# A change to a kernel

A Trainium2 kernel in raw Bass. Each change is traced through the code before it is run; then its result is given, and at the end why.

## The inputs

From the reference program:

~~~python
kernel_name = 'mk_adaln_ffn_d4_seqx_r8_fb1cd3'
~~~

The reference program's inputs, by name, type and shape:

~~~text
x: float32 [4, 256, 256]
fside_BxSxS_0: float32 [4, 256, 256]
cond_512: float32 [4, 64]
L0_cond_w: float32 [256]
L0_cond_u: float32 [256]
L0_ffn_w_gate: float32 [1024, 256]
L0_ffn_w_up: float32 [1024, 256]
L0_ffn_w_down: float32 [256, 1024]
L1_cond_w: float32 [256]
L1_cond_u: float32 [256]
L1_ffn_rw1: float32 [256, 128]
L1_ffn_rw2: float32 [128, 8]
L1_ffn_w1: float32 [8, 256, 1024]
L1_ffn_b1: float32 [8, 1024]
L1_ffn_w2: float32 [8, 1024, 256]
L1_ffn_b2: float32 [8, 256]
L2_cond_w: float32 [256]
L2_cond_u: float32 [256]
L2_ffn_wq_gate: int32 [704, 256]
L2_ffn_s_gate: float32 [704]
L2_ffn_wq_up: int32 [704, 256]
L2_ffn_s_up: float32 [704]
L2_ffn_wq_down: int32 [256, 704]
L2_ffn_s_down: float32 [256]
L3_cond_w: float32 [256]
L3_cond_u: float32 [256]
L3_ffn_ln_w: float32 [256]
L3_ffn_ln_b: float32 [256]
L3_ffn_W1: float32 [1024, 256]
L3_ffn_b1: float32 [1024]
L3_ffn_W2: float32 [256, 1024]
L3_ffn_b2: float32 [256]
~~~

## The kernel

This version passes the check below. Parts that the changes do not touch are left out, as marked.

~~~python
from contextlib import ExitStack
import concourse.bass as bass
from concourse import mybir
P = 128
ALU = mybir.AluOpType
ACT = mybir.ActivationFunctionType
F32 = mybir.dt.float32
BF16 = mybir.dt.bfloat16
I32 = mybir.dt.int32
U32 = mybir.dt.uint32
AX = mybir.AxisListType
MAGIC = 1.5 * 2.0 ** 23
def bass_adaln_ffn_stack(nc: bass.Bass, A, out: bass.AP):
    B, S, C = A["x_bsc"].shape[0], 256, 256
    NT = B * S
    T = NT // P
    KC = C // P
    L = 4
    H0 = 1024
    HC0 = H0 // P
    E = A["moe_w1"].shape[0]
    HI = A["moe_w1"].shape[2]
    IC = HI // P
    HC2 = A["q_gateT"].shape[1] // P
    HQ = HC2 * P
    H3 = 1024
    HC3 = H3 // P
    NB = C // 32
    RING = 3
    TILES = (2 * NT + E) // P + E
    with ExitStack() as ctx:
        def sb(name, shape, dt=F32):
            return ctx.enter_context(nc.sbuf_tensor(name, shape, dt))
# ... lines 34 to 36 left out
        v = sb("v", [P, KC, NT])
        ek = sb("ek", [P, KC, NT])
# ... lines 39 to 51 stand in the diff
        small = sb("small", [P, 1200])
        wu = sb("wu", [P, 2, L, KC])
        ew = sb("ew", [P, L, KC])
        cond = sb("cond", [P, B, A["cond"].shape[1]])
# ... lines 56 to 61 stand in the diff
        ps = [ctx.enter_context(nc.psum_tensor(f"bank{i}", [P, 512], F32)) for i in range(8)]
        wgu = big[:, 0:4096].rearrange("p (m k h) -> p m k h", m=2, k=KC)
# ... lines 64 to 68 left out
        q2 = [big[:, 14336:14848].bitcast(BF16), yT[:, 0, 0:512].bitcast(BF16)]
        q2T = [w.bitcast(BF16).rearrange("p (c t) -> p c t", c=HC0) for w in (big[:, 14848:15360], yT[:, 1, 512:1024])]
# ... lines 71 to 79 stand in the diff
        EW = B1_AT + HI
        hT = yT[:].rearrange("p k t -> p (k t)")[:, 0:HI].rearrange("p (c t) -> p c t", c=IC)
# ... lines 82 to 108 stand in the diff
        ss = small[:, 0:8]
        amax = small[:, 8:16]
        r_ = small[:, 16:24]
# ... lines 112 to 119 left out
        cb = sb("cb", [2 * E, C])
# ... lines 121 to 132 left out
        top = small[:, 576:592].rearrange("p (k t) -> p k t", k=2)
# ... lines 134 to 150 left out
        ex3 = small[:, 864:1120].rearrange("p (k n) -> p k n", k=4)
# ... lines 152 to 157 left out
        sgu = small[:, 848:860].rearrange("p (m c) -> p m c", m=2)
        st3 = small[:, 1120:1168].rearrange("p (t s) -> p t s", t=T)
        mv3 = small[:, 1168:1184].rearrange("p (t s) -> p t s", t=T)
        pexp = small[:, 1184:1192]
        hrT = db
        NAMES = """zeroed zero_fill ld_v ld_small ld_w ld_w3 ld_cb r1_tr y1_ready y1_tr cum_ready pos_ready
# ... lines 164 to 168 left out
            silu_ready z_ready sq2 amax2 rms2_in rms2_pow scale2 q2_magic q2_ready q2_tr q2T_ready
# ... lines 170 to 177 stand in the diff
        ld_yr = [sem(f"ld_yr_{i}") for i in range(T)]
# ... lines 179 to 190 stand in the diff
                dve.wait_ge(yg_stored[j % 2], 16 * (j // 2))
            ve.tensor_copy(yo[:, j % 2], ps[7][:, 0:C]).then_inc(s["yo_ready"], 1)
        def add_down(dve, ve, i):
# ... lines 194 to 205 stand in the diff
                bank = ps[b][:].bitcast(BF16)
                for j in range(8):
                    if b < 2:
                        src = w3q[:, 0, j * C + b * P:j * C + (b + 1) * P]
                    else:
                        c, k = 4 * (b - 2) + j // 2, j % 2
# ... lines 212 to 230 stand in the diff
            sp.dma_start(cond[:], A["cond"].unsqueeze(0).to_broadcast([P, B, A["cond"].shape[1]])).then_inc(s["ld_small"], 16)
            sp.dma_start(wu[:], A["wu_cols"]).then_inc(s["ld_small"], 16)
            sp.dma_start(sgu, A["s_gu"]).then_inc(s["ld_small"], 16)
            sp.dma_start(yT[:], A["xT"].rearrange("(k p) t -> p k t", p=P)).then_inc(s["ld_xt"], 16)
            for m, n in enumerate(("gateT", "upT")):
                sp.dma_start(wgu[:, m], A[n].rearrange("(k p) h -> p k h", p=P)).then_inc(s["ld_wgu"], 16)
            sp.dma_start(wd, A["downT"].rearrange("(c p) n -> p c n", p=P)).then_inc(s["ld_wd"], 16)
            sp.dma_start(x[:], A["x_bsc"].rearrange("b (s p) c -> p (b s) c", p=P)).then_inc(s["ld_x"], 16)
# ... lines 239 to 245 left out
            for e in range(E):
                if e == RING:
                    sp.wait_ge(s["table_ready"], 1)
                if e >= RING:
                    last = sp.value_load(table[0:1, 2 * TILES + e - RING:2 * TILES + e - RING + 1], min_val=1, max_val=TILES)
                    sp.wait_ge(s["ps2_ready"], last)
                at = (e % RING) * EW
                sp.dma_start(big[:, at:at + W2_AT].rearrange("p (k i) -> p k i", k=KC),
                             A["moe_w1"][e].rearrange("(k p) i -> p k i", p=P)).then_inc(s["ld_w"], 16)
                sp.dma_start(big[:, at + W2_AT:at + B1_AT].rearrange("p (c n) -> p c n", c=IC),
# ... lines 256 to 274 stand in the diff
                sp.dma_start(out_v[:, i], x[:, i]).then_inc(s["stored"], 16)
            sp.wait_ge(s["stored"], 16 * T)
        @block.gpsimd
        def _(pool):
            gp = nc.gpsimd
            steps = [0]
            def link(ins):
                steps[0] += 1
                ins.then_inc(s["pool_step"], 1)
                pool.wait_ge(s["pool_step"], steps[0])
# ... lines 285 to 298 left out
            gp.memset(reset.rearrange("p (e t) -> p e t", t=T)[:, :, 0:1], 0.0).then_inc(s["iota_done"], 1)
# ... lines 300 to 305 stand in the diff
                gp.tensor_tensor(ekv[:, k], ek[:, k], v[:, k], ALU.mult).then_inc(s["ekv_ready"], 1)
# ... lines 307 to 324 left out
            def power(i, src_sem, n, dst, src, dst_sem):
                pool.wait_ge(src_sem, n)
                gp.tensor_tensor(dst, src, pexp[:, 0:dst.shape[1]], ALU.pow).then_inc(dst_sem, 1)
# ... lines 328 to 350 left out
            for n in range(5, 2 * L):
# ... lines 352 to 357 stand in the diff
                half = ex_w[m][:, 1].unsqueeze(2).to_broadcast([P, 64, 32])
                link(gp.tensor_tensor(w3v, w3v, half, ALU.add))
                gp.tensor_tensor(w3q[:, m].rearrange("p (n j) -> p n j", j=32), w3v, half, ALU.subtract).then_inc(s["w3q"], 1)
            for b in range(2):
                pool.wait_ge(yg_stored[b], 16 * (TILES // 2))
            pool.wait_ge(s["crow_ready"], 1)
            pool.wait_ge(s["ratio_ready"], 2 * L)
            gp.indirect_dma_start(out=cb[0:E, :], out_offset=None, in_=YG,
                                  in_offset=bass.IndirectOffsetOnAxis(ap=crow_i[0:E, :], axis=0)).then_inc(s["ld_cb"], 16)
            for i in range(T):
                for k in range(2):
# ... lines 369 to 375 stand in the diff
            steps = [0]
            def link(ins):
                steps[0] += 1
                ins.then_inc(s["act_step"], 1)
                act.wait_ge(s["act_step"], steps[0])
# ... lines 381 to 399 left out
            for m in range(3):
                src = wgu[:, m] if m < 2 else wd
                dst = wgu_t[:, m] if m < 2 else wd_t
# ... lines 403 to 409 left out
            for m in range(3):
# ... lines 411 to 413 left out
                dst = wgu_t[:, m] if m < 2 else wd_t
# ... lines 415 to 477 left out
            def copy_xT(j):
# ... lines 479 to 481 left out
                sc.activation(ygT[:, j % 2].rearrange("p k t -> p (k t)"), ps[0][:, 0:C], ACT.Copy).then_inc(s["xt_copy"], 1)
            def store_yo(j):
                act.wait_ge(s["yo_ready"], j + 1)
                act.dma_start(YG[j * P:(j + 1) * P, :], yo[:, j % 2]).then_inc(yg_stored[j % 2], 16)
# ... lines 486 to 492 stand in the diff
                    act.wait_ge(s["hb_ready"], 2 * j + h + 1)
                    sc.activation(h1[:, h * 512:(h + 1) * 512], h1[:, h * 512:(h + 1) * 512], ACT.Gelu).then_inc(s["h1_ready"], 1)
# ... lines 495 to 497 left out
                    store_yo(j - 1)
# ... lines 499 to 529 stand in the diff
            steps = [0]
            def link(ins):
                steps[0] += 1
                ins.then_inc(s["dve_step"], 1)
                dve.wait_ge(s["dve_step"], steps[0])
# ... lines 535 to 627 left out
            for i in range(T):
                dve.wait_ge(s["stat_sq"], 2 * (i // 2) + 2)
                ve.tensor_reduce(amax[:, i:i + 1], ps[i // 2][:, (i % 2) * C:(i % 2 + 1) * C], AX.X, ALU.max,
                                 apply_absolute_value=True).then_inc(s["stat_max"], 1)
# ... lines 632 to 652 left out
            for q in range(T // 2 + 1):
                c = slice(2 * q, 2 * q + 2)
                if q < T // 2:
# ... lines 656 to 661 left out
                    for i in (2 * q, 2 * q + 1):
                        dve.wait_ge(s["z_ready"], 2 * i + 2)
                        ve.tensor_reduce(amax[:, i:i + 1], z[:, i % 4], AX.X, ALU.max,
                                         apply_absolute_value=True).then_inc(s["amax2"], 1)
# ... lines 666 to 757 left out
            def block_scales(n=64, ex3=ex3):
                link(ve.tensor_scalar(ex3[:, 0, 0:n].bitcast(I32), ex3[:, 0, 0:n].bitcast(I32), 0x7F800000, None, ALU.bitwise_and))
                link(ve.tensor_scalar(ex3[:, 0, 0:n], ex3[:, 0, 0:n], 2.0 ** -120, None, ALU.max))
                ve.tensor_scalar(ex3[:, 1, 0:n], ex3[:, 0, 0:n], MAGIC / 64.0, None, ALU.mult)
                return ve.tensor_scalar(ex3[:, 2, 0:n], ex3[:, 0, 0:n], 127.0 / 64.0, None, ALU.mult)
# ... lines 763 to 766 left out
            for j in range(TILES):
# ... lines 768 to 774 left out
                elif 19 <= j < 23:
                    m = (j - 19) // 2
                    w3v = w3nat[m].rearrange("p (n j) -> p n j", j=32)
                    if j == 19:
                        dve.wait_ge(s["ld_w3"], 32)
                    if j % 2:
                        link(ve.tensor_reduce(ex_w[m][:, 0], w3v, AX.X, ALU.max, apply_absolute_value=True))
                        link(block_scales(64, ex_w[m]))
# ... lines 783 to 866 stand in the diff
            pe.wait_ge(s["wabs"], 1)
            pe.wait_ge(s["consts"], 1)
            te.matmul(ps[7][:, 0:3], onesf[:], wsum, start=True, stop=True).then_inc(s["wabs_sum"], 1)
# ... lines 870 to 895 left out
            for q in range(T // 2 + 1):
# ... lines 897 to 899 left out
                if q >= 1:
# ... lines 901 to 908 left out
                    for i in (2 * q - 2, 2 * q - 1):
# ... lines 910 to 912 left out
# ... lines 913 to 924 stand in the diff
                        ins = te.transpose(ps[bank + i // 2][:, (i % 2) * C + k * P:(i % 2) * C + (k + 1) * P],
                                           ratio[:, l % 2, k, tile_cols(i)], identf[:])
                    if i % 2:
                        ins.then_inc(dst_sem, 1)
            pe.wait_ge(s["ratio_ready"], 4)
# ... lines 930 to 1000 left out
            transpose_w3(pe, te)
# ... lines 1002 to 1059 stand in the diff
    from concourse.bass_utils import run_bass_kernel_spmd as run
    a = {k: np.asarray(w) for k, w in inputs.items()}
    B, S, C = a["x"].shape
# ... lines 1063 to 1066 left out
    hq = -(-a["L2_ffn_s_gate"].shape[0] // 128) * 128
# ... lines 1068 to 1096 left out
    A = {n[3:]: nc.dram_tensor(n, w.shape, mybir.dt.from_np(w.dtype), kind="ExternalInput").ap()
# ... lines 1098 to 1102 left out
~~~

## The check

Each version is built for the chip and then run in the instruction-level simulator with its race detector on. The run must end, and the outputs must be finite and agree with the reference within bounds. A version can fail by a data race, a semaphore race, a deadlock, NaN or inf, wrong values, a read of memory that it has not written, or a refusal by the build. The simulator fills memory that was never written with NaN and refuses most reads of bytes that still belong to an earlier tile. The race detector takes semaphore waits and drains, with what follows from them, as order. Queue order serves between TensorE's matmuls and transposes, except in the row-tile case below; on another engine it does not order a compute instruction's write after an earlier compute instruction's read, whatever the distance. It also counts as data races, when nothing orders them, two engines on one PSUM bank and 32-partition quadrant, reads included; two matmuls from different row tiles of one tiling mode into one bank and quadrant; and two Pool instructions in which different Q7 cores both read or both write the same 16 partitions, the cores being counted from each operand's start partition. A wait on an engine's compute instruction covers its earlier compute instructions. Most reads of SBUF or PSUM bytes last written under another tensor's name are refused, padding included.

## Change 1, to the kernel above

~~~diff
--- before.py
+++ after.py
@@ -39,13 +39,10 @@
         ekv = sb("ekv", [P, KC, NT])
         g = sb("g", [P, 2, KC, NT])
         y1 = sb("y1", [P, T, C])
-        nf = sb("nf", [P, NT])
-        nb = sb("nb", [P, NT])
-        df = sb("df", [P, NT])
-        db = sb("db", [P, NT])
-        gv = sb("gv", [P, NT])
-        decay = sb("decay", [P, NT + 1])
-        template = sb("template", [P, NT + 1])
+        scr = sb("scr", [P, 7360])
+        nf, nb, df, db, gv = (scr[:, i * NT:(i + 1) * NT] for i in range(5))
+        decay = scr[:, 5 * NT:6 * NT + 1]
+        template = scr[:, 6 * NT + 8:7 * NT + 9]
         ratio = sb("ratio", [P, 2, KC, NT])
         yT = sb("yT", [P, KC, NT])
         big = sb("big", [P, 16384])
@@ -56,6 +53,7 @@
         tf = sb("tf", [P, 4, B])
         identf = sb("identf", [P, P])
         identb = sb("identb", [P, P], BF16)
+        pick = sb("pick", [P, P], BF16)
         onesf = sb("onesf", [P, P])
         magic = sb("magic", [P, 2])
         w3T = sb("w3T", [P, 2, KC * H3], BF16)
@@ -71,9 +69,9 @@
         q0 = yT[:, 0].bitcast(BF16).rearrange("p (t c) -> p t c", t=T)
         squares = yT[:, 1, 0:512].bitcast(BF16)
         POOL_SUMS = (2, 3, 5, 6, 7)
-        gvs = [big[:, 15360:16384] if n == 1 else gv[:] for n in range(2 * L)]
+        gvs = [big[:, 15360:16384] if n == 1 else gv for n in range(2 * L)]
         inv_at = lambda n: yT[:, 0] if n == 4 else inv0[n % 2]
-        den = [df[:], nf[:]]
+        den = [df, nf]
         inv0 = [y1[:, 4 * k:4 * k + 4].rearrange("p t c -> p (t c)") for k in range(2)]
         silu0 = big[:, 15360:16384].rearrange("p (b n) -> p b n", b=2)
         W2_AT, B1_AT = KC * HI, KC * HI + IC * C
@@ -82,27 +80,29 @@
         h1 = yT[:].rearrange("p k t -> p (k t)")[:, HI:2 * HI]
         gcT = big[0:2 * E, RING * EW:RING * EW + NT]
         yr = [y1[:], g[:, 0].rearrange("p k (a c) -> p (k a) c", c=C)]
-        qgu = big[:, 0:2 * KC * HQ].rearrange("p (m k h) -> p m k h", m=2, k=KC)
-        qd = big[:, 3072:3072 + HC2 * C].rearrange("p (c n) -> p c n", c=HC2)
-        h2T = big[:, 4608:4608 + HC2 * NT].rearrange("p (c t) -> p c t", c=HC2)
-        silu2 = big[:, 10752:11776].rearrange("p (b n) -> p b n", b=2)
-        sdrow = big[:, 11776:12032]
-        lnw = big[:, 12032:12288]
-        lnb = big[:, 12288:12544]
-        b1row = big[0:1, 12544:13568]
-        b2row = big[0:1, 13568:13824]
-        y3 = big[:, 0:2048].rearrange("p (t c) -> p t c", t=T)
-        xh = big[:, 2048:4096].rearrange("p (t c) -> p t c", t=T)
-        res = big[:, 4096:5120].bitcast(BF16).rearrange("p (t c) -> p t c", t=T)
-        hb = big[:, 5120:6144].bitcast(BF16).rearrange("p (t c) -> p t c", t=T)
-        hq = big[:, 6144:7168].bitcast(BF16).rearrange("p (t c) -> p t c", t=T)
-        hqT = big[:, 7168:8192].bitcast(BF16).rearrange("p (k t) -> p k t", k=KC)
-        a3 = big[:, 8192:9216].bitcast(BF16).rearrange("p (b n) -> p b n", b=2)
-        gl3 = big[:, 9216:10240].bitcast(BF16).rearrange("p (b n) -> p b n", b=2)
-        m3 = df
-        q3 = big[:, 10240:10752].bitcast(BF16)
-        q3T = big[:, 10752:11776].bitcast(BF16).rearrange("p (b c t) -> p b c t", b=2, c=HC3)
-        o3 = big[:, 13824:14080]
+        qgu = scr[:, 0:3072].rearrange("p (m k h) -> p m k h", m=2, k=KC)
+        qd = scr[:, 3072:4608].rearrange("p (c n) -> p c n", c=HC2)
+        sdrow = scr[:, 4608:4864]
+        lnw = scr[:, 4864:5120]
+        brf = scr[:, 5120:6400]
+        lnb = scr[:, 6400:6656]
+        br = scr[:, 6656:7296].bitcast(BF16)
+        G = T // 2
+        h2T = [big[:, 1536 * j:1536 * (j + 1)].rearrange("p (c t) -> p c t", c=HC2) for j in range(2)]
+        silu2 = [big[:, 3072 + 256 * j:3328 + 256 * j] for j in range(3)]
+        y3 = [big[:, 3840 + 512 * j:4352 + 512 * j] for j in range(2)]
+        res = big[:, 4864:5888].bitcast(BF16).rearrange("p (t c) -> p t c", t=T)
+        xh = big[:, 5888:6400].rearrange("p (t c) -> p t c", t=2)
+        hb = big[:, 6400:6656].bitcast(BF16).rearrange("p (t c) -> p t c", t=2)
+        hq = [big[:, 6656 + 256 * j:6912 + 256 * j].bitcast(BF16).rearrange("p (t c) -> p t c", t=2) for j in range(2)]
+        hqT = [big[:, 7168 + 256 * j:7424 + 256 * j].bitcast(BF16).rearrange("p (k t) -> p k t", k=KC) for j in range(2)]
+        a3 = [big[:, 7680 + 512 * j:8192 + 512 * j].bitcast(BF16) for j in range(2)]
+        gl3 = [big[:, 8704 + 512 * j:9216 + 512 * j].bitcast(BF16) for j in range(2)]
+        m3 = big[:, 9728:10752]
+        q3 = [big[:, 10752 + 512 * j:11264 + 512 * j].bitcast(BF16) for j in range(2)]
+        q3T = [big[:, 11776 + 512 * j:12288 + 512 * j].bitcast(BF16).rearrange("p (c t) -> p c t", c=HC3) for j in range(2)]
+        ob = [big[:, 12800 + 128 * j:12928 + 128 * j].bitcast(BF16) for j in range(2)]
+        ob2 = big[:, 13056:13184].bitcast(BF16)
         w3nat = [ek[:].rearrange("p k t -> p (k t)"), ekv[:].rearrange("p k t -> p (k t)")]
         w3q = v[:].rearrange("p k t -> p (k t)").bitcast(BF16).rearrange("p (m n) -> p m n", m=2)
         r3t = g[:, 1].rearrange("p k t -> p (k t)").rearrange("p (t c) -> p t c", t=T)
@@ -170,8 +170,8 @@
             down_ready x_l0 xt_tr sig1 yT_ready rh_ready rh_gelu logits lg_shift lg_exp masks_ready counts
             gate_ready gcT_tr gcT_ready ps1_ready ps2_ready x_l1 bias_ready l1_done clamped2 w3amax w3exp
             w3q w3t w3_copy l2_int xt2_tr sig2 y2T_ready gu2_ready silu2_ready h2_ready down2 x_l2 scaled2
-            r3_tr r3_copy sig3 y3_ready var3 pow3 ln3 hq3 hq3_tr hq3T u3_ready a3_ready g3_ready q3_ready
-            q3_add q3_addin q3_tr q3T_ready d3_ready o3_ready x_done stored""".split()
+            r3_tr r3_copy sig3 y3_ready var3 pow3 hq3 hq3_tr hq3T u3_ready a3_ready g3_ready q3_ready
+            q3_tr q3T_ready d3_ready ob_ready x_done stored w3_copy2 r3_copy2 bias_added l3_rows br_ready""".split()
         s = {n: sem(n) for n in NAMES}
         ld_xg = [sem(f"ld_xg_{i}") for i in range(3)]
         yg_stored = [sem(f"yg_stored_{i}") for i in range(2)]
@@ -179,12 +179,6 @@
         block = ctx.enter_context(nc.Block())
         def tile_cols(i):
             return slice(i * P, (i + 1) * P)
-        def copy_q3T(act, sc, i):
-            act.wait_ge(s["q3_tr"], i + 1)
-            if i >= 2:
-                act.wait_ge(s["d3_ready"], i - 1)
-            sc.activation(q3T[:, i % 2], ps[4 + i % 2][:].bitcast(BF16).rearrange("p (c t) -> p c t", c=HC3),
-                          ACT.Copy).then_inc(s["q3T_ready"], 1)
         def copy_yo(dve, ve, j):
             dve.wait_ge(s["ps2_ready"], j + 1)
             if j >= 2:
@@ -194,12 +188,6 @@
             dve.wait_ge(s["down_ready"], i + 1)
             ve.scalar_tensor_tensor(x[:, i], ps[2 + i % 2][:, 0:C], fx[:, 1, i:i + 1], x[:, i],
                                     ALU.mult, ALU.add).then_inc(s["x_l0"], 1)
-        def finish_tile(dve, ve, link, i):
-            dve.wait_ge(s["d3_ready"], i + 1)
-            ob = o3.bitcast(BF16)
-            link(ve.tensor_copy(ob[:, 0:C], ps[6 + i % 2][:, 0:C]))
-            link(ve.tensor_tensor(ob[:, C:2 * C], ob[:, 0:C], res[:, i], ALU.add))
-            ve.tensor_tensor(x[:, i], x[:, i], ob[:, C:2 * C], ALU.add).then_inc(s["x_done"], 1)
         def transpose_w3(pe, te):
             pe.wait_ge(s["w3q"], 2)
             for b in range(4):
@@ -212,19 +200,6 @@
                         src = w3q[:, 1, k * H3 + c * P:k * H3 + (c + 1) * P]
                     ins = te.transpose(bank[:, j * P:(j + 1) * P], src, identb[:])
                 ins.then_inc(s["w3t"], 1)
-        def down3(pe, te, i):
-            pe.wait_ge(s["q3_ready"], i + 1)
-            if i >= 2:
-                pe.wait_ge(s["q3T_ready"], i - 1)
-            for c in range(HC3):
-                ins = te.transpose(ps[4 + i % 2][:].bitcast(BF16)[:, c * P:(c + 1) * P], q3[:, c * P:(c + 1) * P], identb[:])
-            ins.then_inc(s["q3_tr"], 1)
-            pe.wait_ge(s["q3T_ready"], i + 1)
-            if i >= 2:
-                pe.wait_ge(s["x_done"], i - 1)
-            for c in range(HC3):
-                te.matmul(ps[6 + i % 2][:, 0:C], q3T[:, i % 2, c], w3T[:, 1, c * C:(c + 1) * C], start=(c == 0), stop=False)
-            te.matmul(ps[6 + i % 2][:, 0:C], onesf[0:1, :], b2row, start=False, stop=True).then_inc(s["d3_ready"], 1)
         @block.sync
         def _(sp):
             sp.dma_start(v[:], A["kT"].rearrange("(k p) t -> p k t", p=P)).then_inc(s["ld_v"], 16)
@@ -256,19 +231,6 @@
                              A["moe_w2"][e].rearrange("(c p) n -> p c n", p=P)).then_inc(s["ld_w"], 16)
                 sp.dma_start(big[:, at + B1_AT:at + EW], A["moe_b1"][e:e + 1].to_broadcast([P, HI])).then_inc(s["ld_w"], 16)
                 sp.wait_ge(s["ld_w"], 48 * (e + 1))
-            sp.wait_ge(s["ratio_ready"], 2 * L)
-            sp.dma_start(w3nat[0].rearrange("p (c k) -> p c k", c=HC3),
-                         A["w3a"].rearrange("(c p) k -> p c k", p=P)).then_inc(s["ld_w3"], 16)
-            sp.dma_start(w3nat[1].rearrange("p (c k) -> p c k", c=KC),
-                         A["w3b"].rearrange("(c p) k -> p c k", p=P)).then_inc(s["ld_w3"], 16)
-            sp.wait_ge(s["ps2_ready"], TILES)
-            for m, n in enumerate(("q_gateT", "q_upT")):
-                sp.dma_start(qgu[:, m].bitcast(I32), A[n].rearrange("(k p) h -> p k h", p=P)).then_inc(s["ld_l2"], 16)
-            sp.dma_start(qd.bitcast(I32), A["q_downT"].rearrange("(c p) n -> p c n", p=P)).then_inc(s["ld_l2"], 16)
-            for dst, n in ((sdrow, "s_down"), (lnw, "ln_w"), (lnb, "ln_b")):
-                sp.dma_start(dst, A[n].unsqueeze(0).to_broadcast([P, C])).then_inc(s["ld_l3rows"], 16)
-            sp.dma_start(b1row, A["b3a"].unsqueeze(0)).then_inc(s["ld_l3rows"], 16)
-            sp.dma_start(b2row, A["b3b"].unsqueeze(0)).then_inc(s["ld_l3rows"], 16)
             out_v = out.rearrange("b (s p) c -> p (b s) c", p=P)
             for i in range(T):
                 sp.wait_ge(s["x_done"], i + 1)
@@ -300,6 +262,10 @@
             link(gp.affine_select(out=identf[:], in_=identf[:], compare_op=ALU.not_equal, fill=1.0, base=0,
                                   pattern=[[-1, P]], channel_multiplier=1))
             gp.tensor_copy(identb[:], identf[:]).then_inc(s["consts"], 1)
+            gp.memset(pick[:], 0.0)
+            for row in (0, 64, 96):
+                ins = gp.memset(pick[row:row + 1, :], 1.0)
+            link(ins)
             pool.wait_ge(s["ld_v"], 16)
             for k in range(KC):
                 pool.wait_ge(s["ek_ready"], k + 1)
@@ -352,6 +318,12 @@
                 make_g(n)
                 sum_den(n)
                 sum_num(n)
+            pool.wait_ge(s["ld_l3rows"], 16 * 5)
+            link(gp.tensor_copy(br, brf))
+            link(gp.tensor_tensor(brf[64:P], brf[64:P], br[64:P], ALU.subtract))
+            link(gp.tensor_copy(br[64:P], brf[64:P]))
+            link(gp.tensor_tensor(brf[96:P], brf[96:P], br[96:P], ALU.subtract))
+            gp.tensor_copy(br[96:P], brf[96:P]).then_inc(s["br_ready"], 1)
             for m in range(2):
                 pool.wait_ge(s["w3exp"], m + 1)
                 w3v = w3nat[m].rearrange("p (n j) -> p n j", j=32)
@@ -369,7 +341,8 @@
                     gp.indirect_dma_start(out=yr[k][:, i], out_offset=None, in_=YG,
                                           in_offset=bass.IndirectOffsetOnAxis(ap=posi[:, k, i:i + 1], axis=0))\
                       .then_inc(ld_yr[i], 16)
-            power(0, s["var3"], 1, r_, ss, s["pow3"])
+            for p in range(G):
+                power(p, s["var3"], p + 1, r_[:, 2 * p:2 * p + 2], ss[:, 2 * p:2 * p + 2], s["pow3"])
         @block.scalar
         def _(act):
             sc = nc.scalar
@@ -486,7 +459,26 @@
             for j in range(3):
                 load_xg(j)
             copy_xT(0)
+            def load_w3():
+                act.wait_ge(s["ratio_ready"], 2 * L)
+                act.dma_start(w3nat[0].rearrange("p (c k) -> p c k", c=HC3),
+                              A["w3a"].rearrange("(c p) k -> p c k", p=P)).then_inc(s["ld_w3"], 16)
+                act.dma_start(w3nat[1].rearrange("p (c k) -> p c k", c=KC),
+                              A["w3b"].rearrange("(c p) k -> p c k", p=P)).then_inc(s["ld_w3"], 16)
+            def load_l2():
+                for m, n in enumerate(("q_gateT", "q_upT")):
+                    act.dma_start(qgu[:, m].bitcast(I32), A[n].rearrange("(k p) h -> p k h", p=P)).then_inc(s["ld_l2"], 16)
+                act.dma_start(qd.bitcast(I32), A["q_downT"].rearrange("(c p) n -> p c n", p=P)).then_inc(s["ld_l2"], 16)
+            def load_rows():
+                for dst, n in ((sdrow, "s_down"), (lnw, "ln_w"), (lnb, "ln_b"), (brf[:, 0:H3], "b3a"), (brf[:, H3:H3 + C], "b3b")):
+                    act.dma_start(dst, A[n].unsqueeze(0).to_broadcast([P, A[n].shape[0]])).then_inc(s["ld_l3rows"], 16)
             for j in range(TILES):
+                if j == 18:
+                    load_w3()
+                elif j == 19:
+                    load_rows()
+                elif j == 20:
+                    load_l2()
                 if j + 1 < TILES:
                     copy_xT(j + 1)
                 for h in range(2):
@@ -499,31 +491,83 @@
                 act.wait_ge(s["hT_tr"], 2 * j + 1)
                 sc.activation(hT[:, 0:4], ps[5][:].rearrange("p (c t) -> p c t", c=4), ACT.Copy).then_inc(s["hT_copy"], 1)
             store_yo(TILES - 1)
-            for n in range(4):
-                act.wait_ge(s["xt2_tr"], n + 1)
-                sc.activation(yT[:, n % 2, (n // 2) * 512:(n // 2 + 1) * 512], ps[(4, 5, 0, 1)[n]][:], ACT.Sigmoid).then_inc(s["sig2"], 1)
-            for n in range(2 * HC2):
-                c = n % HC2
+            for b in range(2, 4):
+                act.wait_ge(s["w3t"], b + 1)
+                sc.activation(w3T[:, 1, (b - 2) * 1024:(b - 1) * 1024], ps[b][:].bitcast(BF16), ACT.Copy).then_inc(s["w3_copy2"], 1)
+            for b in range(2, 4):
+                act.wait_ge(s["r3_tr"], b + 1)
+                sc.activation(r3t[:, 2 * b:2 * b + 2].rearrange("p t c -> p (t c)"), ps[4 + b][:], ACT.Copy).then_inc(s["r3_copy2"], 1)
+            def sigmoid_l2(p):
+                act.wait_ge(s["xt2_tr"], p + 1)
+                sc.activation(yT[:, :, 256 * p:256 * (p + 1)], ps[7 * p % 3][:].rearrange("p (k t) -> p k t", k=KC),
+                              ACT.Sigmoid).then_inc(s["sig2"], 1)
+            def sigmoid_l3(p):
+                act.wait_ge(s["x_l2"], p + 1)
+                if p >= 2:
+                    act.wait_ge(s["y3_ready"], p - 1)
+                sc.activation(y3[p % 2], x[:, 2 * p:2 * p + 2].rearrange("p t c -> p (t c)"), ACT.Sigmoid).then_inc(s["sig3"], 1)
+            def silu_l2(p, c):
+                n = HC2 * p + c
                 act.wait_ge(s["gu2_ready"], n + 1)
-                if n >= 2:
-                    act.wait_ge(s["h2_ready"], n - 1)
-                sc.activation(silu2[:, n % 2], ps[4 + 2 * (n % 2)][:], ACT.Silu,
+                if n >= 3:
+                    act.wait_ge(s["h2_ready"], n - 2)
+                sc.activation(silu2[n % 3], ps[(7 * p + 1 + c) % 3][:, 0:256], ACT.Silu,
                               scale=sgu[:, 0, c:c + 1]).then_inc(s["silu2_ready"], 1)
-            for i in range(T):
-                act.wait_ge(s["x_l2"], i + 1)
-                sc.activation(y3[:, i], x[:, i], ACT.Sigmoid).then_inc(s["sig3"], 1)
-            for i in range(T):
+            def copy_hqT(p):
+                act.wait_ge(s["hq3_tr"], p + 1)
+                sc.activation(hqT[p % 2], ps[6][:].bitcast(BF16)[:, 0:512].rearrange("p (k t) -> p k t", k=KC),
+                              ACT.Copy).then_inc(s["hq3T"], 1)
+            def gelu_l3(i):
                 for h in range(2):
                     n = 2 * i + h
                     act.wait_ge(s["u3_ready"], n + 1)
-                    link(sc.activation(a3[:, i % 2, h * 512:(h + 1) * 512], ps[n % 4][:], ACT.Copy))
-                    if h == 0 and i >= 2:
-                        act.wait_ge(s["q3_ready"], i - 1)
-                    sc.activation(gl3[:, i % 2, h * 512:(h + 1) * 512], a3[:, i % 2, h * 512:(h + 1) * 512],
-                                  ACT.Gelu_apprx_tanh).then_inc(s["g3_ready"], 1)
-                if i >= 1:
-                    copy_q3T(act, sc, i - 1)
-            copy_q3T(act, sc, T - 1)
+                    ins = sc.activation(a3[i % 2][:, h * 512:(h + 1) * 512], ps[4 + h][:], ACT.Copy)
+                    ins.then_inc(s["a3_ready"], 1)
+                act.wait_ge(s["a3_ready"], 2 * i + 2)
+                if i >= 2:
+                    act.wait_ge(s["q3_ready"], i - 1)
+                sc.activation(gl3[i % 2], a3[i % 2], ACT.Gelu_apprx_tanh).then_inc(s["g3_ready"], 1)
+            def copy_q3T(i):
+                act.wait_ge(s["q3_tr"], i + 1)
+                if i >= 2:
+                    act.wait_ge(s["d3_ready"], i - 1)
+                sc.activation(q3T[i % 2], ps[6][:].bitcast(BF16).rearrange("p (c t) -> p c t", c=HC3),
+                              ACT.Copy).then_inc(s["q3T_ready"], 1)
+            def copy_ob(i):
+                act.wait_ge(s["d3_ready"], i + 1)
+                if i >= 2:
+                    act.wait_ge(s["x_done"], i - 1)
+                sc.activation(ob[i % 2], ps[7][:, 0:C], ACT.Copy).then_inc(s["ob_ready"], 1)
+            sigmoid_l2(0)
+            for p in range(G + 2):
+                first, second = 2 * p - 4, 2 * p - 3
+                if 1 <= p <= G:
+                    sigmoid_l3(p - 1)
+                if p < G:
+                    silu_l2(p, 0)
+                if p >= 2:
+                    copy_q3T(first)
+                if p < G:
+                    silu_l2(p, 1)
+                if p >= 2:
+                    copy_ob(first)
+                if p < G:
+                    silu_l2(p, 2)
+                    silu_l2(p, 3)
+                if p >= 2:
+                    copy_q3T(second)
+                if p < G:
+                    silu_l2(p, 4)
+                if p >= 2:
+                    copy_ob(second)
+                if p < G:
+                    silu_l2(p, 5)
+                if 1 <= p <= G:
+                    copy_hqT(p - 1)
+                    gelu_l3(2 * p - 2)
+                    gelu_l3(2 * p - 1)
+                if p + 1 < G:
+                    sigmoid_l2(p + 1)
         @block.vector
         def _(dve):
             ve = nc.vector
@@ -783,84 +827,140 @@
                     else:
                         ve.tensor_tensor(w3v, w3v, ex_w[m][:, 2].unsqueeze(2).to_broadcast([P, 64, 32]),
                                          ALU.min).then_inc(s["w3exp"], 1)
+                elif j == 23:
+                    dve.wait_ge(s["ld_l2"], 48)
+                    ve.tensor_scalar(qgu, qgu.bitcast(I32), 128.0, None, ALU.subtract)
+                    dve.wait_ge(s["ld_l3rows"], 16 * 5)
+                    ve.scalar_tensor_tensor(qd, qd.bitcast(I32), 128.0, sdrow.unsqueeze(1).to_broadcast([P, HC2, C]),
+                                            ALU.subtract, ALU.mult).then_inc(s["l2_int"], 1)
                 if j >= 1:
                     copy_yo(dve, ve, j - 1)
                 dve.wait_ge(s["hT_tr"], 2 * j + 2)
                 ve.tensor_copy(hT[:, 4:8], ps[6][:].rearrange("p (c t) -> p c t", c=4)).then_inc(s["hT_copy2"], 1)
             copy_yo(dve, ve, TILES - 1)
-            for b in range(4):
+            for b in range(2):
                 dve.wait_ge(s["w3t"], b + 1)
-                ve.tensor_copy(w3T[:, b // 2, (b % 2) * 1024:(b % 2 + 1) * 1024], ps[b][:].bitcast(BF16)).then_inc(s["w3_copy"], 1)
-            for b in range(T // 2):
+                ve.tensor_copy(w3T[:, 0, b * 1024:(b + 1) * 1024], ps[b][:].bitcast(BF16)).then_inc(s["w3_copy"], 1)
+            for b in range(2):
                 dve.wait_ge(s["r3_tr"], b + 1)
                 ve.tensor_copy(r3t[:, 2 * b:2 * b + 2].rearrange("p t c -> p (t c)"), ps[4 + b][:]).then_inc(s["r3_copy"], 1)
-            dve.wait_ge(s["ld_l2"], 48)
-            ve.tensor_scalar(qgu, qgu.bitcast(I32), 128.0, None, ALU.subtract)
-            ve.tensor_scalar(qd, qd.bitcast(I32), 128.0, None, ALU.subtract).then_inc(s["l2_int"], 1)
-            for i in range(T):
-                dve.wait_ge(ld_yr[i], 32)
-                for k in range(2):
-                    link(ve.scalar_tensor_tensor(x[:, i], yr[k][:, i], top[:, k, i:i + 1], x[:, i], ALU.mult, ALU.add))
-                dve.wait_ge(s["bias_ready"], i + 1)
-                ve.tensor_tensor(x[:, i], x[:, i], ps[i % 4][:, 0:C], ALU.add).then_inc(s["l1_done"], 1)
-            for n in range(4):
-                dve.wait_ge(s["sig2"], n + 1)
-                c = slice((n // 2) * 512, (n // 2 + 1) * 512)
-                ve.tensor_tensor(yT[:, n % 2, c], yT[:, n % 2, c], ratio[:, 0, n % 2, c], ALU.mult).then_inc(s["y2T_ready"], 1)
-            for n in range(2 * HC2):
-                c, h = n % HC2, n // HC2
+            def pair(w, p):
+                return w[:, 2 * p:2 * p + 2].rearrange("p t c -> p (t c)")
+            for p in range(G):
+                dve.wait_ge(s["bias_ready"], p + 1)
+                ve.tensor_tensor(pair(x, p), pair(x, p), ps[p][:], ALU.add).then_inc(s["bias_added"], 1)
+            def combine(p):
+                for i in (2 * p, 2 * p + 1):
+                    dve.wait_ge(ld_yr[i], 32)
+                    dve.wait_ge(s["bias_added"], p + 1)
+                    link(ve.scalar_tensor_tensor(x[:, i], yr[0][:, i], top[:, 0, i:i + 1], x[:, i], ALU.mult, ALU.add))
+                    ve.scalar_tensor_tensor(x[:, i], yr[1][:, i], top[:, 1, i:i + 1], x[:, i], ALU.mult, ALU.add).then_inc(s["l1_done"], 1)
+            def scale_y2T(p):
+                dve.wait_ge(s["sig2"], p + 1)
+                c = slice(256 * p, 256 * (p + 1))
+                ve.tensor_tensor(yT[:, :, c], yT[:, :, c], ratio[:, 0, :, c], ALU.mult).then_inc(s["y2T_ready"], 1)
+            def gate_l2(p, c):
+                n = HC2 * p + c
                 dve.wait_ge(s["silu2_ready"], n + 1)
-                ve.scalar_tensor_tensor(h2T[:, c, h * 512:(h + 1) * 512], ps[5 + 2 * (n % 2)][:], sgu[:, 1, c:c + 1],
-                                        silu2[:, n % 2], ALU.mult, ALU.mult).then_inc(s["h2_ready"], 1)
-            dve.wait_ge(s["ld_l3rows"], 16 * 5)
-            for i in range(T):
-                dve.wait_ge(s["down2"], i + 1)
-                t = nf[:, (i % 2) * C:(i % 2 + 1) * C]
-                link(ve.tensor_tensor(t, ps[i % 2][:, 0:C], sdrow, ALU.mult))
-                ve.tensor_tensor(x[:, i], x[:, i], t, ALU.add).then_inc(s["x_l2"], 1)
-            dve.wait_ge(s["r3_copy"], 4)
-            for i in range(T):
-                dve.wait_ge(s["sig3"], i + 1)
-                ve.tensor_tensor(res[:, i], y3[:, i], r3t[:, i], ALU.mult).then_inc(s["y3_ready"], 1)
-            for i in range(T):
-                dve.wait_ge(s["y3_ready"], i + 1)
-                link(ve.bn_stats(st3[:, i], res[:, i]))
-                ins = ve.bn_aggr(mv3[:, i], st3[:, i])
-            link(ins)
-            ve.tensor_scalar(ss, mv3[:, :, 1], 1e-5, None, ALU.add).then_inc(s["var3"], 1)
-            dve.wait_ge(s["pow3"], 1)
-            for i in range(T):
-                ins = ve.tensor_scalar(xh[:, i], res[:, i], mv3[:, i, 0:1], r_[:, i:i + 1], ALU.subtract, ALU.mult)
-            link(ins)
-            link(ve.tensor_tensor(xh, xh, lnw.unsqueeze(1).to_broadcast([P, T, C]), ALU.mult))
-            link(ve.tensor_tensor(hb, xh, lnb.unsqueeze(1).to_broadcast([P, T, C]), ALU.add))
-            hb3 = hb.rearrange("p t (n j) -> p (t n) j", j=32)
-            xh3 = xh.rearrange("p t (n j) -> p (t n) j", j=32)
-            link(ve.tensor_reduce(ex3[:, 0], hb3, AX.X, ALU.max, apply_absolute_value=True))
-            link(block_scales())
-            link(ve.tensor_tensor(hb3, hb3, ex3[:, 2].unsqueeze(2).to_broadcast([P, 64, 32]), ALU.min))
-            link(ve.tensor_tensor(xh3, hb3, ex3[:, 1].unsqueeze(2).to_broadcast([P, 64, 32]), ALU.add))
-            ve.tensor_tensor(hq.rearrange("p t (n j) -> p (t n) j", j=32), xh3,
-                             ex3[:, 1].unsqueeze(2).to_broadcast([P, 64, 32]), ALU.subtract).then_inc(s["hq3"], 1)
-            for q in range(2):
-                dve.wait_ge(s["hq3_tr"], q + 1)
-                ve.tensor_copy(hqT[:, :, q * 512:(q + 1) * 512],
-                               ps[6 + q][:].bitcast(BF16).rearrange("p (k t) -> p k t", k=KC)).then_inc(s["hq3T"], 1)
-            for i in range(T):
-                dve.wait_ge(s["g3_ready"], 2 * i + 2)
-                g3 = gl3[:, i % 2].rearrange("p (n j) -> p n j", j=32)
-                mm = m3.rearrange("p (n j) -> p n j", j=32)
+                if p >= 2:
+                    dve.wait_ge(s["down2"], p - 1)
+                ve.scalar_tensor_tensor(h2T[p % 2][:, c], ps[(7 * p + 1 + c) % 3][:, 256:512], sgu[:, 1, c:c + 1],
+                                        silu2[n % 3], ALU.mult, ALU.mult).then_inc(s["h2_ready"], 1)
+            def add_l2(p):
+                dve.wait_ge(s["down2"], p + 1)
+                dve.wait_ge(s["l1_done"], 2 * p + 2)
+                ve.tensor_tensor(pair(x, p), pair(x, p), ps[3][:], ALU.add).then_inc(s["x_l2"], 1)
+            def norm_stats(p):
+                dve.wait_ge(s["sig3"], p + 1)
+                dve.wait_ge(s["r3_copy"], 2)
+                dve.wait_ge(s["r3_copy2"], 2)
+                ve.tensor_tensor(pair(res, p), y3[p % 2], pair(r3t, p), ALU.mult).then_inc(s["y3_ready"], 1)
+                dve.wait_ge(s["y3_ready"], p + 1)
+                for i in (2 * p, 2 * p + 1):
+                    ins = ve.bn_stats(st3[:, i], res[:, i])
+                link(ins)
+                for i in (2 * p, 2 * p + 1):
+                    ins = ve.bn_aggr(mv3[:, i], st3[:, i])
+                link(ins)
+                ve.tensor_scalar(ss[:, 2 * p:2 * p + 2], mv3[:, 2 * p:2 * p + 2, 1], 1e-5, None, ALU.add).then_inc(s["var3"], 1)
+            def norm_apply(p):
+                for t in range(2):
+                    ins = ve.scalar_tensor_tensor(xh[:, t], res[:, 2 * p + t], mv3[:, 2 * p + t, 0:1], lnw, ALU.subtract, ALU.mult)
+                link(ins)
+                dve.wait_ge(s["pow3"], p + 1)
+                for t in range(2):
+                    ins = ve.scalar_tensor_tensor(hb[:, t], xh[:, t], r_[:, 2 * p + t:2 * p + t + 1], lnb, ALU.mult, ALU.add)
+                link(ins)
+            def norm_quant(p):
+                hb3 = hb.rearrange("p t (n j) -> p (t n) j", j=32)
+                xh3 = xh.rearrange("p t (n j) -> p (t n) j", j=32)
+                link(ve.tensor_reduce(ex3[:, 0, 0:16], hb3, AX.X, ALU.max, apply_absolute_value=True))
+                link(block_scales(16))
+                link(ve.tensor_tensor(hb3, hb3, ex3[:, 2, 0:16].unsqueeze(2).to_broadcast([P, 16, 32]), ALU.min))
+                link(ve.tensor_tensor(xh3, hb3, ex3[:, 1, 0:16].unsqueeze(2).to_broadcast([P, 16, 32]), ALU.add))
+                if p >= 2:
+                    dve.wait_ge(s["hq3_tr"], p - 1)
+                ve.tensor_tensor(hq[p % 2].rearrange("p t (n j) -> p (t n) j", j=32), xh3,
+                                 ex3[:, 1, 0:16].unsqueeze(2).to_broadcast([P, 16, 32]), ALU.subtract).then_inc(s["hq3"], 1)
+                dve.wait_ge(s["hq3"], p + 1)
+            def gelu_scales(i):
+                dve.wait_ge(s["g3_ready"], i + 1)
+                g3 = gl3[i % 2].rearrange("p (n j) -> p n j", j=32)
                 link(ve.tensor_reduce(ex3[:, 0, 0:32], g3, AX.X, ALU.max, apply_absolute_value=True))
                 link(block_scales(32))
+            def gelu_quant(i):
+                g3 = gl3[i % 2].rearrange("p (n j) -> p n j", j=32)
+                mm = m3.rearrange("p (n j) -> p n j", j=32)
                 link(ve.tensor_tensor(g3, g3, ex3[:, 2, 0:32].unsqueeze(2).to_broadcast([P, 32, 32]), ALU.min))
                 link(ve.tensor_tensor(mm, g3, ex3[:, 1, 0:32].unsqueeze(2).to_broadcast([P, 32, 32]), ALU.add))
-                if i >= 1:
-                    dve.wait_ge(s["q3_tr"], i)
-                ve.tensor_tensor(q3.rearrange("p (n j) -> p n j", j=32), mm,
+                if i >= 2:
+                    dve.wait_ge(s["q3_tr"], i - 1)
+                ve.tensor_tensor(q3[i % 2].rearrange("p (n j) -> p n j", j=32), mm,
                                  ex3[:, 1, 0:32].unsqueeze(2).to_broadcast([P, 32, 32]), ALU.subtract).then_inc(s["q3_ready"], 1)
-                if i >= 1:
-                    finish_tile(dve, ve, link, i - 1)
-            finish_tile(dve, ve, link, T - 1)
+                dve.wait_ge(s["q3_ready"], i + 1)
+            def finish_tile(i):
+                dve.wait_ge(s["ob_ready"], i + 1)
+                link(ve.tensor_tensor(ob2, ob[i % 2], res[:, i], ALU.add))
+                ve.tensor_tensor(x[:, i], x[:, i], ob2, ALU.add).then_inc(s["x_done"], 1)
+                dve.wait_ge(s["x_done"], i + 1)
+            combine(0)
+            scale_y2T(0)
+            for p in range(G + 2):
+                if 1 <= p <= G:
+                    add_l2(p - 1)
+                if 2 <= p <= G + 1:
+                    gelu_scales(2 * p - 3)
+                if p < G:
+                    gate_l2(p, 0)
+                if 2 <= p <= G + 1:
+                    gelu_quant(2 * p - 3)
+                if p < G:
+                    gate_l2(p, 1)
+                if 1 <= p <= G:
+                    norm_stats(p - 1)
+                if p + 1 < G:
+                    combine(p + 1)
+                if 1 <= p <= G:
+                    norm_apply(p - 1)
+                if p < G:
+                    gate_l2(p, 2)
+                if 1 <= p <= G:
+                    norm_quant(p - 1)
+                if p < G:
+                    gate_l2(p, 3)
+                if p >= 2:
+                    finish_tile(2 * p - 4)
+                if p < G:
+                    gate_l2(p, 4)
+                    gate_l2(p, 5)
+                if p >= 2:
+                    finish_tile(2 * p - 3)
+                if 1 <= p <= G:
+                    gelu_scales(2 * p - 2)
+                if p + 1 < G:
+                    scale_y2T(p + 1)
+                if 1 <= p <= G:
+                    gelu_quant(2 * p - 2)
         @block.tensor
         def _(pe):
             te = nc.tensor
@@ -913,12 +1013,6 @@
                         for c in range(HC0):
                             ins = te.matmul(ps[2 + i % 2][:, 0:C], q2T[i % 2][:, c], wd_t[:, c], start=(c == 0), stop=(c == HC0 - 1))
                         ins.then_inc(s["down_ready"], 1)
-            def transpose_x(h):
-                pe.wait_ge(s["l1_done"], 4 * h + 4)
-                for k in range(KC):
-                    for i in range(4):
-                        ins = te.transpose(ps[4 - 4 * h + k][:, i * P:(i + 1) * P], x[:, 4 * h + i, k * P:(k + 1) * P], identf[:])
-                    ins.then_inc(s["xt2_tr"], 1)
             def ratio_to_tokens(l, bank, dst_sem):
                 for i in range(T):
                     for k in range(KC):
@@ -1002,58 +1096,115 @@
             pe.wait_ge(s["ratio_ready"], 2 * L)
             pe.wait_ge(s["yo_ready"], TILES)
             ratio_to_tokens(3, 4, s["r3_tr"])
-            pe.wait_ge(s["w3_copy"], 4)
+            pe.wait_ge(s["w3_copy"], 2)
+            pe.wait_ge(s["w3_copy2"], 2)
             pe.wait_ge(s["ld_b2"], 16)
             pe.wait_ge(s["ld_cb"], 16)
             for i in range(T):
-                if i >= 4:
-                    pe.wait_ge(s["l1_done"], i - 3)
-                te.matmul(ps[i % 4][:, 0:C], gcT[:, tile_cols(i)], cb[:], start=True, stop=True).then_inc(s["bias_ready"], 1)
-            transpose_x(0)
-            pe.wait_ge(s["l2_int"], 1)
-            for n in range(2 * HC2):
-                c, h = n % HC2, n // HC2
-                if n == 2:
-                    transpose_x(1)
-                pe.wait_ge(s["y2T_ready"], KC * (h + 1))
+                ins = te.matmul(ps[i // 2][:, (i % 2) * C:(i % 2 + 1) * C], gcT[:, tile_cols(i)], cb[:], start=True, stop=True)
+                if i % 2:
+                    ins.then_inc(s["bias_ready"], 1)
+            def x_to_channels(p):
+                pe.wait_ge(s["l1_done"], 2 * p + 2)
+                if p == 0:
+                    pe.wait_ge(s["bias_added"], G)
+                else:
+                    pe.wait_ge(s["h2_ready"], HC2 * p - 2)
+                for k in range(KC):
+                    for t in range(2):
+                        ins = te.transpose(ps[7 * p % 3][:, k * 256 + t * P:k * 256 + (t + 1) * P],
+                                           x[:, 2 * p + t, k * P:(k + 1) * P], identf[:])
+                ins.then_inc(s["xt2_tr"], 1)
+            def gate_up_l2(p, c):
+                n = HC2 * p + c
+                if c == 0:
+                    pe.wait_ge(s["y2T_ready"], p + 1)
                 if n >= 2:
-                    pe.wait_ge(s["h2_ready"], n - 1)
+                    pe.wait_ge(s["h2_ready"], n - 2 if c > 1 else n - 1 if c == 1 else n)
                 for m in range(2):
                     for k in range(KC):
-                        ins = te.matmul(ps[4 + 2 * (n % 2) + m][:], qgu[:, m, k, c * P:(c + 1) * P],
-                                        yT[:, k, h * 512:(h + 1) * 512], start=(k == 0), stop=(k == KC - 1))
+                        ins = te.matmul(ps[(7 * p + 1 + c) % 3][:, m * 256:(m + 1) * 256], qgu[:, m, k, c * P:(c + 1) * P],
+                                        yT[:, k, 256 * p:256 * (p + 1)], start=(k == 0), stop=(k == KC - 1))
                 ins.then_inc(s["gu2_ready"], 1)
-            pe.wait_ge(s["h2_ready"], 2 * HC2)
-            for i in range(T):
-                if i >= 2:
-                    pe.wait_ge(s["x_l2"], i - 1)
-                for c in range(HC2):
-                    ins = te.matmul(ps[i % 2][:, 0:C], h2T[:, c, tile_cols(i)], qd[:, c], start=(c == 0), stop=(c == HC2 - 1))
+            def down_l2(p):
+                pe.wait_ge(s["h2_ready"], HC2 * (p + 1))
+                if p >= 1:
+                    pe.wait_ge(s["x_l2"], p)
+                for t in range(2):
+                    for c in range(HC2):
+                        ins = te.matmul(ps[3][:, t * C:(t + 1) * C], h2T[p % 2][:, c, t * P:(t + 1) * P], qd[:, c],
+                                        start=(c == 0), stop=(c == HC2 - 1))
                 ins.then_inc(s["down2"], 1)
-            pe.wait_ge(s["hq3"], 1)
-            pe.wait_ge(s["r3_copy"], 4)
-            for q in range(2):
-                for i in range(4):
+            def norm_to_channels(p):
+                pe.wait_ge(s["hq3"], p + 1)
+                if p >= 1:
+                    pe.wait_ge(s["q3T_ready"], 2 * p)
+                else:
+                    pe.wait_ge(s["r3_copy"], 2)
+                    pe.wait_ge(s["r3_copy2"], 2)
+                for k in range(KC):
+                    for t in range(2):
+                        ins = te.transpose(ps[6][:].bitcast(BF16)[:, k * 256 + t * P:k * 256 + (t + 1) * P],
+                                           hq[p % 2][:, t, k * P:(k + 1) * P], identb[:])
+                ins.then_inc(s["hq3_tr"], 1)
+            def up_l3(i):
+                pe.wait_ge(s["hq3T"], i // 2 + 1)
+                for h in range(2):
+                    if i >= 1:
+                        pe.wait_ge(s["a3_ready"], 2 * i - 1 + h)
+                    elif h == 0:
+                        pe.wait_ge(s["br_ready"], 1)
                     for k in range(KC):
-                        ins = te.transpose(ps[6 + q][:].bitcast(BF16)[:, k * 512 + i * P:k * 512 + (i + 1) * P],
-                                           hq[:, 4 * q + i, k * P:(k + 1) * P], identb[:])
-                ins.then_inc(s["hq3_tr"], 1)
-            pe.wait_ge(s["hq3T"], 2)
-            pe.wait_ge(s["w3_copy"], 4)
-            pe.wait_ge(s["ld_l3rows"], 16 * 5)
-            for i in range(T + 1):
-                if i < T:
-                    for h in range(2):
-                        n = 2 * i + h
-                        if n >= 4:
-                            pe.wait_ge(s["g3_ready"], n - 3)
-                        hs = slice(h * 512, (h + 1) * 512)
-                        for k in range(KC):
-                            te.matmul(ps[n % 4][:], hqT[:, k, tile_cols(i)], w3T[:, 0, k * H3 + h * 512:k * H3 + (h + 1) * 512],
-                                      start=(k == 0), stop=False)
-                        te.matmul(ps[n % 4][:], onesf[0:1, :], b1row[:, hs], start=False, stop=True).then_inc(s["u3_ready"], 1)
+                        te.matmul(ps[4 + h][:], hqT[i // 2 % 2][:, k, (i % 2) * P:(i % 2 + 1) * P],
+                                  w3T[:, 0, k * H3 + h * 512:k * H3 + (h + 1) * 512], start=(k == 0), stop=False)
+                    te.matmul(ps[4 + h][:], pick[:], br[:, h * 512:(h + 1) * 512], start=False, stop=True).then_inc(s["u3_ready"], 1)
+            def turn_l3(i):
+                pe.wait_ge(s["q3_ready"], i + 1)
+                if i % 2 == 0:
+                    pe.wait_ge(s["hq3T"], i // 2 + 1)
+                else:
+                    pe.wait_ge(s["q3T_ready"], i)
+                for c in range(HC3):
+                    ins = te.transpose(ps[6][:].bitcast(BF16)[:, c * P:(c + 1) * P], q3[i % 2][:, c * P:(c + 1) * P], identb[:])
+                ins.then_inc(s["q3_tr"], 1)
+            def down_l3(i):
+                pe.wait_ge(s["q3T_ready"], i + 1)
                 if i >= 1:
-                    down3(pe, te, i - 1)
+                    pe.wait_ge(s["ob_ready"], i)
+                for c in range(HC3):
+                    te.matmul(ps[7][:, 0:C], q3T[i % 2][:, c], w3T[:, 1, c * C:(c + 1) * C], start=(c == 0), stop=False)
+                te.matmul(ps[7][:, 0:C], pick[:], br[:, H3:H3 + C], start=False, stop=True).then_inc(s["d3_ready"], 1)
+            x_to_channels(0)
+            pe.wait_ge(s["l2_int"], 1)
+            for p in range(G + 2):
+                if p < G:
+                    gate_up_l2(p, 0)
+                if p >= 2:
+                    turn_l3(2 * p - 4)
+                if p < G:
+                    gate_up_l2(p, 1)
+                if p >= 2:
+                    down_l3(2 * p - 4)
+                if p < G:
+                    gate_up_l2(p, 2)
+                    gate_up_l2(p, 3)
+                if p >= 2:
+                    turn_l3(2 * p - 3)
+                if p < G:
+                    gate_up_l2(p, 4)
+                if p >= 2:
+                    down_l3(2 * p - 3)
+                if p < G:
+                    gate_up_l2(p, 5)
+                if 1 <= p <= G:
+                    norm_to_channels(p - 1)
+                    up_l3(2 * p - 2)
+                if p + 1 < G:
+                    x_to_channels(p + 1)
+                if 1 <= p <= G:
+                    up_l3(2 * p - 1)
+                if p < G:
+                    down_l2(p)
 def kernel(**inputs):
     import numpy as np
     import concourse.bacc as bacc
~~~

### Trace

1. Hunks in order.
 - SBUF: nf, nb, df, db, gv, decay and template become slices of one tensor `scr` [P, 7360].
 - `pick` [P, P] BF16 is new.
 - The layer-2/3 views move: weights, rows, `brf` and `br` into `scr`; the pipeline buffers into `big`.
 - Names: ln3, q3_add, q3_addin and o3_ready go; ob_ready, w3_copy2, r3_copy2, bias_added, l3_rows and br_ready come.
 - copy_q3T, finish_tile and down3 leave their old places.
 - SP loses the w3, l2 and row loads.
 - Pool gains the `pick` memsets, the split of `br`, and G = 4 powers.
 - ACT gains load_w3, load_rows and load_l2 at j = 18, 19, 20, and a pair pipeline.
 - DVE gains the int conversion at j = 23 and a pair pipeline.
 - PE uses banks 0-2 for layer-2 gate/up, 3 for down, 4-5 for up3, 6 for turns and 7 for down3.

2. Space and aliasing. The old seven tensors took 5·1024 + 2·1025 = 7170 words; `scr` takes 7360, and `pick` adds 256 bytes. Growth is about 1 KiB; the total cannot be formed. Slices: template spans 6152 to 7177, and br spans 6656 to 7296, inside 7360. `scr` is one name, so its old and new views do not cross names. Are the old views dead when loaded over? load_w3 waits `ratio_ready` 2 * L before load_rows and load_l2 on the same ACT stream, so every ratio has been formed. The exact last readers stand in lines left out; nothing printed contradicts this.

3. Meaning of `pick` and `br`. brf holds the bias on all partitions. `gp.tensor_copy(br, brf)` gives the bf16 head. Rows 64 to 127 become the rounded residual, and rows 96 to 127 the second residual. The matmul with ones at rows 0, 64 and 96 sums head + residual + second residual. The values agree with the fp32 bias closely. Both operands are bf16, as are hqT and w3T, so the operand pair is legal.

4. Order among the `pick` writes on Pool:
   `gp.memset(pick[:], 0.0)`
   `for row in (0, 64, 96): ins = gp.memset(pick[row:row + 1, :], 1.0)`
   `link(ins)`
 Only the last memset is linked. Is the zero fill ordered before the row fills? The first carries no then_inc and no wait follows it. In the zero fill, starting at partition 0, partitions 64-79 belong to core 4 and 96-111 to core 6. The row 64 memset starts at 64, and the check counts cores from each operand's start partition, so core 0 writes partition 64. Row 96 is likewise written by core 0. So core 4 and core 0 both write partition 64 of `pick`, with no semaphore between.
 The Trainium skill's GPSIMD page says consecutive Pool instructions are not a barrier between the Q7 cores. Core 0 can finish its share of the zero fill and write row 64 before core 4 zeroes it. Row 0 is safe, being core 0 both times. link(ins) comes after the row 96 fill and orders only what follows. The check names this as a data race. Nothing in the printed lines removes it.

5. The split of `br` has the same shape of question. `link(gp.tensor_copy(br, brf))` waits before the 64:P subtraction, and every later one is linked too, up to the last copy of 96:P, whose consumer on PE waits br_ready 1 in up_l3(0). Inside the split the order is closed. The last copy is not linked, though: the next Pool compute is `link(gp.tensor_tensor(w3v, w3v, half, ALU.add))` after a w3exp wait, which says nothing about br_ready. There core 0 reads partitions 96-111 and then core 6 reads them, in other tensors. Whether the check counts that does not matter after step 4.

6. Deadlock around the moved loads. DVE at j = 19 waits ld_w3 32; ACT issues those at j = 18 after ratio_ready 8. DVE's earlier ratio work is left out, but it precedes j = 19. Pool waits ld_l3rows 80: five loads, 5·16 = 80, issued at ACT j = 19. DVE j = 23 waits ld_l2 48 (three loads, issued at j = 20) and 80. Counts agree.

7. PE bank order. Bias matmuls put tiles 2p, 2p+1 in bank p, after w3_copy 2 and w3_copy2 2 have emptied banks 0-3. x_to_channels(0) writes bank 0 after bias_added 4. gate_up_l2(0,0) takes bank 1, c = 1 bank 2, and c = 2 bank 0, waiting y2T_ready 1 (which follows the sigmoid's read) and h2_ready. For p = 1: x_to_channels uses bank 7 % 3 = 1, last used by n = 3; it waits h2_ready 4, which covers n = 3. Then c = 0 uses bank 2, last n = 4, and waits n = 6 ≥ 5; c = 1 uses bank 0, last n = 5, and waits 6. Closed.

8. Bank 6: norm_to_channels(0) waits r3_copy 2 and r3_copy2 2. turn_l3(0) waits hq3T 1, turn_l3(1) waits q3T_ready 1, norm_to_channels(1) is after turn_l3(1) and waits q3T_ready 2, and turn_l3(2) waits hq3T 2. Banks 4-5: up_l3(1) waits a3_ready 1 and 2, one per half. Bank 7: down_l3(i) waits ob_ready i. Bank 3: down_l2(1) waits x_l2 1, and down_l2(0) comes after bias_added 4. All closed.

9. Reuse on in-order queues, where a write after an own read needs a wait. a3[i % 2] at i = 2 follows ACT's copy_q3T(0), which waits q3_tr 1, from q3_ready 1, from g3_ready 1, so the Gelu read is covered. DVE's xh and ex3 are covered by waits on hq3 and q3_ready. ob2 is covered by the x_done wait, and ob by x_done i - 1.

10. The pipeline at its ends: at p = 5 PE does turn_l3(6), down_l3(6), turn_l3(7), down_l3(7); ACT copies 6 and 7; DVE does gelu_scales(7), gelu_quant(7), finish 6 and 7. x_done reaches 8, and SP's stores end. No cycle appears.

11. Weighing: the pair pipeline is consistently guarded. What is met first is step 4's unordered zero fill against the row 64 and 96 fills of `pick`, near the kernel's start and on every schedule. Wrong values would be possible only if core 4 or 6 ran late. The forecast is that the race detector refuses this version with a data race on `pick`.

Verdict before the run: it fails with a data race (chance of passing: 11 in 100).

### Result

The version failed with a data race.

~~~text
RaceCondition: Single-core race (core 0)
WRITE(pick) without proper synchronization with prior op WRITE(pick) which is Pool instruction #22, but this WRITE is only synchronized with Pool instructions through #20.
Prior Instruction I-190 :  PL Memset out=[dt.bfloat16@pick_set:[[128, 128], [1, 128]]] mode=Const constant=0 
Current Instruction I-191 :  PL Memset out=[dt.bfloat16@pick_set:[[128, 1], [1, 128]]] mode=Const constant=16256 
~~~

## Trying a fix

Step 4 found it: Pool #22, I-190, is the zero fill of `pick`; I-191 is a one-row fill, ordered only through #20. Its adjacency points to row 0, which step 4 wrongly called safe. Step 5's unlinked last `br` copy gets a wait too.

~~~diff
--- before.py
+++ after.py
@@ -263,5 +263,5 @@
                                   pattern=[[-1, P]], channel_multiplier=1))
             gp.tensor_copy(identb[:], identf[:]).then_inc(s["consts"], 1)
-            gp.memset(pick[:], 0.0)
+            link(gp.memset(pick[:], 0.0))
             for row in (0, 64, 96):
                 ins = gp.memset(pick[row:row + 1, :], 1.0)
@@ -325,4 +325,5 @@
             link(gp.tensor_tensor(brf[96:P], brf[96:P], br[96:P], ALU.subtract))
             gp.tensor_copy(br[96:P], brf[96:P]).then_inc(s["br_ready"], 1)
+            pool.wait_ge(s["br_ready"], 1)
             for m in range(2):
                 pool.wait_ge(s["w3exp"], m + 1)
~~~

The linked zero fill completes before any row fill, and the three rows share no partition. The wait on `br_ready` keeps the copy starting at partition 96 apart from the following full-partition Pool work; its count 1 comes from that copy, so it cannot deadlock. No space is added. The remaining risk is a later fault hidden by this early stop, in the reused `scr` slices or the loads moved to ACT, whose older readers are partly left out. Chance of passing: 70 in 100.

The patched version passed the check.

The pass confirms that `link(gp.memset(pick[:], 0.0))` cures the refused pair: each row fill now starts after the zero fill has completed. Whether `pool.wait_ge(s["br_ready"], 1)` was needed is not shown, since no run tested it alone. The row fills write separate partitions and need no further wait. The patched version was not run on a chip.

## Why change 1 failed

The deciding rule comes from the check: on Pool, queue order alone does not order a write after a write to the same bytes, even where one Q7 core makes both; a semaphore wait or a drain must. Before the change there was no `pick` to protect: the bias matmuls took `onesf[0:1, :]`.

A chip is exposed too (not run). At row 0 only the checker's rule stands against it, as core 0 writes it both times, but rows 64 and 96 carry the hazard between cores that step 4 describes.

The trace in hindsight. Step 4 decided it. It is false in "Row 0 is safe, being core 0 both times": the checker refuses an unordered write over a write there as well, and the reported pair is that one, since I-191 directly follows I-190 and row 0 is the first fill in the code. Step 11 therefore names the wrong first pair in "against the row 64 and 96 fills".

Step 5 left open the unlinked last `br` copy against the `w3v` add: cores 0 and 1 against 6 and 7 on partitions 96 to 127. The patched version does not have this, since it waits `br_ready`. Whether the checker would have refused it is not run. Step 2 rested on left-out lines for the last readers of the old views; the patched version settles that doubt for the simulator only.

To carry over. When a Pool instruction writes a buffer and further Pool instructions write over parts of it, check that a wait or a drain stands between the fill and the first patch that overlaps it, not just after the last; patches that start at another partition may run on a different Q7 core than the fill did.
